# A change to a kernel

A Trainium2 kernel in raw Bass. Each change is traced through the code before it is run; then its result is given, and at the end why.

## The reference

~~~python
import numpy as np
import jax
import jax.numpy as jnp
def _softmax(x, axis=-1):
    return jax.nn.softmax(x, axis=axis)
def _gelu(x):
    return jax.nn.gelu(x, approximate=True)
def _silu(x):
    return jax.nn.silu(x)
def _sigmoid(x):
    return jax.nn.sigmoid(x)
def _layernorm(x, axis=-1, eps=1e-05):
    m = jnp.mean(x, axis=axis, keepdims=True)
    v = jnp.var(x, axis=axis, keepdims=True)
    return (x - m) / jnp.sqrt(v + eps)
def _scatter_add(tgt, idx, src, axis=0):
    return tgt.at[idx].add(src)
def _segment_sum(src, seg, n):
    return jax.ops.segment_sum(src, seg, n)
kernel_name = 'mk_macaron_d1_jaxref_r8_b718cc'
def setup_inputs(seed: int=0):
    np.random.seed(seed)
    _w = jnp.asarray
    def _L0_attn_setup():
        import jax, jax.numpy as jnp
        import numpy as np
        import math
        D_MODEL = 128
        N_HEADS = 16
        D_HEAD = D_MODEL // N_HEADS
        MAX_SEQ_LEN = 256
        BASE = 10000.0
        def _rope_tables(L):
            pos = jnp.arange(L, dtype=jnp.float32)[:, None]
            freqs = jnp.exp(-math.log(BASE) * jnp.arange(0, D_HEAD, 2, dtype=jnp.float32) / D_HEAD)
            angles = pos * freqs
            return (jnp.sin(angles), jnp.cos(angles))
        def _apply_rope(x, sin, cos):
            s = sin[None, :, None, :]
            c = cos[None, :, None, :]
            x_even, x_odd = (x[..., ::2], x[..., 1::2])
            rot_even = x_even * c - x_odd * s
            rot_odd = x_even * s + x_odd * c
            return jnp.stack([rot_even, rot_odd], axis=-1).reshape(x.shape)
        key = jax.random.key(seed)
        k0, k1, k2, k3, k4 = jax.random.split(key, 5)
        B, L = (2, 256)
        scale = 1.0 / math.sqrt(D_MODEL)
        return {'x': jax.random.normal(k0, (B, L, D_MODEL), dtype=jnp.float32), 'W_q': jax.random.normal(k1, (D_MODEL, D_MODEL), dtype=jnp.float32) * scale, 'W_k': jax.random.normal(k2, (D_MODEL, D_MODEL), dtype=jnp.float32) * scale, 'W_v': jax.random.normal(k3, (D_MODEL, D_MODEL), dtype=jnp.float32) * scale, 'W_o': jax.random.normal(k4, (D_MODEL, D_MODEL), dtype=jnp.float32) * scale}
    _L0_attn_in = _L0_attn_setup()
    def _L0_ffn_setup():
        import jax, jax.numpy as jnp
        import numpy as np
        B, S, H, F, E = (1, 256, 128, 256, 8)
        def _swiglu(x, wg, wu, wd):
            return jax.nn.silu(x @ wg.T) * (x @ wu.T) @ wd.T
        key = jax.random.key(seed)
        ks = jax.random.split(key, 8)
        sc = 1.0 / np.sqrt(H)
        scf = 1.0 / np.sqrt(F)
        return {'hidden_states': jax.random.normal(ks[0], (B, S, H), jnp.float32), 'gate_w': jax.random.normal(ks[1], (E, H), jnp.float32) * sc, 'shared_gate': jax.random.normal(ks[2], (F, H), jnp.float32) * sc, 'shared_up': jax.random.normal(ks[3], (F, H), jnp.float32) * sc, 'shared_down': jax.random.normal(ks[4], (H, F), jnp.float32) * scf, 'r_gate': jax.random.normal(ks[5], (E, F, H), jnp.float32) * sc, 'r_up': jax.random.normal(ks[6], (E, F, H), jnp.float32) * sc, 'r_down': jax.random.normal(ks[7], (E, H, F), jnp.float32) * scf}
    _L0_ffn_in = _L0_ffn_setup()
    _d = {'L0_attn_x': _L0_attn_in['x'], 'L0_attn_W_q': _L0_attn_in['W_q'], 'L0_attn_W_k': _L0_attn_in['W_k'], 'L0_attn_W_v': _L0_attn_in['W_v'], 'L0_attn_W_o': _L0_attn_in['W_o'], 'L0_ffn_gate_w': _L0_ffn_in['gate_w'], 'L0_ffn_shared_gate': _L0_ffn_in['shared_gate'], 'L0_ffn_shared_up': _L0_ffn_in['shared_up'], 'L0_ffn_shared_down': _L0_ffn_in['shared_down'], 'L0_ffn_r_gate': _L0_ffn_in['r_gate'], 'L0_ffn_r_up': _L0_ffn_in['r_up'], 'L0_ffn_r_down': _L0_ffn_in['r_down']}
    _x0 = _d['L0_attn_x']
    _d['L0_attn_x'] = jax.random.normal(jax.random.fold_in(jax.random.key(seed), 1), (8, 256, 128), dtype=_x0.dtype)
    del _x0
    return _d
def reference(L0_attn_x, L0_attn_W_q, L0_attn_W_k, L0_attn_W_v, L0_attn_W_o, L0_ffn_gate_w, L0_ffn_shared_gate, L0_ffn_shared_up, L0_ffn_shared_down, L0_ffn_r_gate, L0_ffn_r_up, L0_ffn_r_down):
    def _L0_attn_ref(x, W_q, W_k, W_v, W_o):
        import jax, jax.numpy as jnp
        import numpy as np
        import math
        D_MODEL = 128
        N_HEADS = 16
        D_HEAD = D_MODEL // N_HEADS
        MAX_SEQ_LEN = 256
        BASE = 10000.0
        def _rope_tables(L):
            pos = jnp.arange(L, dtype=jnp.float32)[:, None]
            freqs = jnp.exp(-math.log(BASE) * jnp.arange(0, D_HEAD, 2, dtype=jnp.float32) / D_HEAD)
            angles = pos * freqs
            return (jnp.sin(angles), jnp.cos(angles))
        def _apply_rope(x, sin, cos):
            s = sin[None, :, None, :]
            c = cos[None, :, None, :]
            x_even, x_odd = (x[..., ::2], x[..., 1::2])
            rot_even = x_even * c - x_odd * s
            rot_odd = x_even * s + x_odd * c
            return jnp.stack([rot_even, rot_odd], axis=-1).reshape(x.shape)
        B, L, _ = x.shape
        sin, cos = _rope_tables(L)
        q = (x @ W_q.T).reshape(B, L, N_HEADS, D_HEAD)
        k = (x @ W_k.T).reshape(B, L, N_HEADS, D_HEAD)
        v = (x @ W_v.T).reshape(B, L, N_HEADS, D_HEAD)
        q = _apply_rope(q, sin, cos)
        k = _apply_rope(k, sin, cos)
        scores = jnp.einsum('blhd,bshd->bhls', q, k) / math.sqrt(D_HEAD)
        weights = jax.nn.softmax(scores, axis=-1)
        out = jnp.einsum('bhls,bshd->blhd', weights, v).reshape(B, L, D_MODEL)
        return out @ W_o.T
    def _L0_ffn_ref(hidden_states, gate_w, shared_gate, shared_up, shared_down, r_gate, r_up, r_down):
        import jax, jax.numpy as jnp
        import numpy as np
        B, S, H, F, E = (1, 256, 128, 256, 8)
        def _swiglu(x, wg, wu, wd):
            return jax.nn.silu(x @ wg.T) * (x @ wu.T) @ wd.T
        b, s, h = hidden_states.shape
        x = hidden_states.reshape(-1, h)
        shared_out = _swiglu(x, shared_gate, shared_up, shared_down)
        logits = x @ gate_w.T
        top_id = jnp.argmax(logits, axis=-1)
        score = jax.nn.sigmoid(jnp.max(logits, axis=-1))
        xs = x * score[:, None]
        def body(acc, ws):
            wg, wu, wd, e = ws
            xe = jnp.where((top_id == e)[:, None], xs, 0.0)
            return (acc + _swiglu(xe, wg, wu, wd), None)
        acc0 = jnp.zeros_like(x)
        routed_out, _ = jax.lax.scan(body, acc0, (r_gate, r_up, r_down, jnp.arange(E)))
        return (shared_out + routed_out).reshape(b, s, h)
    x = L0_attn_x
    x = x + 0.5 * _L0_ffn_ref(_layernorm(x, axis=-1), L0_ffn_gate_w, L0_ffn_shared_gate, L0_ffn_shared_up, L0_ffn_shared_down, L0_ffn_r_gate, L0_ffn_r_up, L0_ffn_r_down)
    x = x + _L0_attn_ref(_layernorm(x, axis=-1), L0_attn_W_q, L0_attn_W_k, L0_attn_W_v, L0_attn_W_o)
    x = x + 0.5 * _L0_ffn_ref(_layernorm(x, axis=-1), L0_ffn_gate_w, L0_ffn_shared_gate, L0_ffn_shared_up, L0_ffn_shared_down, L0_ffn_r_gate, L0_ffn_r_up, L0_ffn_r_down)
    return x
_drawn_inputs = setup_inputs
def setup_inputs(seed=0):
    import zlib
    import numpy as np
    out = dict(_drawn_inputs(seed))
    spreads = {}
    factors = {}
    for name, (base, spread) in spreads.items():
        noise = np.random.default_rng([zlib.crc32(name.encode()), seed]).standard_normal(out[name].shape)
        drawn = base * np.exp(spread * noise) if base else spread * noise
        out[name] = jnp.asarray(drawn.astype(out[name].dtype))
    for name, factor in factors.items():
        out[name] = (out[name] * factor).astype(out[name].dtype)
    return out
~~~

## The kernel

This version passes the check below. Parts that the changes do not touch are left out, as marked.

~~~python
from contextlib import ExitStack
import concourse.bass as bass
from concourse import mybir
from concourse.alu_op_type import AluOpType as ALU
import numpy as np
ACT = mybir.ActivationFunctionType
AX = mybir.AxisListType
F32 = mybir.dt.float32
BF16 = mybir.dt.bfloat16
I32 = mybir.dt.int32
U32 = mybir.dt.uint32
P = 128
D = 128
B, L = 8, 256
H, DH = 16, 8
F = 256
E = 8
N = B * L
TILES = N // P
CHUNK = 4
CHUNKS = TILES // CHUNK
SLOT_TILES = TILES + E - 1
FIRST = (4, 12)
# ... lines 24 to 29 stand in the diff
PIECES = [(0, 2), (2, 4), (4, 8), (8, 12), (12, 14), (14, TILES)]
LOAD_OF = [k for k, (j0, j1) in enumerate(LOADS) for j in range(j0, j1)]
ROW = D + 1
EPS = 1e-5
KROWS = 64
MCOL = 6 * DH
QUADS = H // 4
def build(nc, x_in, wqkv_in, wo_in, wgate_in, shgu_in, shdn_in, rgu_in, rdn_in, tab_in, tabb_in, out):
    ctx = ExitStack()
    with ctx:
        def sb(name, shape, dt):
            return ctx.enter_context(nc.sbuf_tensor(name, shape, dt))
        def sem(name):
            return ctx.enter_context(nc.semaphore(name))
        def sems(name, n):
            return [sem(f"{name}{i}") for i in range(n)]
        x = sb("x", [P, TILES, D], F32)
        wqkv = sb("wqkv", [D, 3 * D], F32)
# ... lines 48 to 50 left out
        shdn = sb("shdn", [P, 2, D], F32)
# ... lines 52 to 65 left out
        tile_row = tab[:, o:o + SLOT_TILES]
        o += SLOT_TILES
# ... lines 68 to 97 left out
        ended = sb("ended", [1, SLOT_TILES, 3 * E], F32)
        expertf = sb("expertf", [1, SLOT_TILES], F32)
        expert = sb("expert", [1, SLOT_TILES], I32)
        xs = sb("xs", [P, TILES, ROW], F32)
        sgate = sb("sgate", [P, 2, 512], F32)
        sh = sb("sh", [P, 2, 2, 512], F32)
        xg = sb("xg", [P, SLOT_TILES, ROW], F32)
        spare = sb("spare", [P, SLOT_TILES], I32)
# ... lines 106 to 109 left out
        ys = sb("ys", [P, SLOT_TILES, D], F32)
        yg = xs[:, :, 0:D]
        xs_dram = nc.dram_tensor("xs_sorted", (SLOT_TILES * P, ROW), F32, kind="Internal").ap()
        xs_slots = xs_dram.rearrange("(j p) d -> p j d", p=P)
        y_dram = nc.dram_tensor("y_by_token", (N + SLOT_TILES * P, D), F32, kind="Internal").ap()
        stats2 = sb("stats2", [P, 2, 6], F32)
        meanvar2 = sb("meanvar2", [P, 2, 2, 2], F32)
        rstd2 = sb("rstd2", [P, 2, 2], F32)
        xn2 = sb("xn2", [P, 2, 2, D], F32)
        xnT2 = sb("xnT2", [D, 2, L], F32)
        rc = sb("rc", [P, 2, 2 * D], F32)
        rs = sb("rs", [P, 2, 2 * D], F32)
        rot = sb("rot", [P, 2, 2 * D], F32)
        rem = sb("rem", [P, 2, 2 * D], F32)
        parts = [sb(f"parts{u}", [P, 2, 2, H, KROWS], BF16) for u in range(2)]
        qT = [sb(f"qT{u}", [P, H // 2, L], BF16) for u in range(2)]
        kT = [sb(f"kT{u}", [P, H // 2, 2, L], BF16) for u in range(2)]
        vstage = sb("vstage", [P, 2, 2, D], F32)
        vx = [sb(f"vx{u}", [P, 2, H, 32], F32) for u in range(2)]
        negmax = sb("negmax", [P, 2, 2, H], F32)
        mrem = sb("mrem", [P, 2, H // 2], F32)
        probs = sb("probs", [P, 8, 2 * L], F32)
        pvs = sb("pvs", [P, 2, L], F32)
        rden = sb("rden", [P, 16, 2], F32)
        oatt = sb("oatt", [P, 2, D], F32)
# ... lines 135 to 141 stand in the diff
        def logits_of(n, b):
            s = STEP[n][b]
            return logits_bank[n][b][:, 0:(s.stop - s.start) * E]
        def turned_bank(n, c):
            return bank[2 * n + c % 2]
        x_loaded = sems("x_loaded", CHUNKS)
        gate_loaded = sem("gate_loaded")
        tab_loaded, shw_loaded, rw_loaded, aw_loaded = (sem(n) for n in ("tab_loaded", "shw_loaded", "rw_loaded", "aw_loaded"))
        consts_set, slots_set, slots_cleared = sem("consts_set"), sem("slots_set"), sem("slots_cleared")
        ln_stats, ln_rstd, xn_ready = sem("ln_stats"), sem("ln_rstd"), sem("xn_ready")
        xT_filled, xT_copied = sem("xT_filled"), sem("xT_copied")
        lg_filled = sem("lg_filled")
        top_ready, tanh_ready, score_ready, onehot_ready = (sem(n) for n in ("top_ready", "tanh_ready", "score_ready", "onehot_ready"))
        rank_filled, slot_ready = sem("rank_filled"), sem("slot_ready")
        xs_ready, scattered = sems("xs_ready", 2), sems("scattered", 2)
        expert_ready = sem("expert_ready")
        sg_filled, su_filled, ssilu, sh_ready, sy_filled, sy_added = (sem(n) for n in ("sg_filled", "su_filled", "ssilu", "sh_ready", "sy_filled", "sy_added"))
        xg_loaded = sems("xg_loaded", len(LOADS))
        gT_filled, gT_copied, gu_filled, rsilu, rh_ready = (sem(n) for n in ("gT_filled", "gT_copied", "gu_filled", "rsilu", "rh_ready"))
        hT_filled, hT_copied, ry_filled, ys_ready = (sem(n) for n in ("hT_filled", "hT_copied", "ry_filled", "ys_ready"))
        y_scattered, y_loaded = sems("y_scattered", 2), sems("y_loaded", len(PIECES))
        ffn_added, out_stored = sem("ffn_added"), sem("out_stored")
        dve_step, pool_step = sem("dve_step"), sem("pool_step")
        uses = ["qa", "ka", "qkv0", "qkv1", "back", "mb", "qb", "kb", "oT", "wo", "ma", "xT"]
        lag = dict(qa=1, ka=1, qkv0=2, qkv1=2, back=-1, mb=0, qb=1, kb=1, oT=-1, wo=-1, ma=1, xT=3)
        filled = {n: sem("filled_" + n) for n in uses}
        emptied = {n: sem("emptied_" + n) for n in uses}
        a_stats, a_rstd, a_xn = sem("a_stats"), sem("a_rstd"), sem("a_xn")
        roped, rotated, part1, rem_ready, part2, part3, vx_ready = (sem(n) for n in ("roped", "rotated", "part1", "rem_ready", "part2", "part3", "vx_ready"))
        s_filled, s_reduced, m_split = sem("s_filled"), sem("s_reduced"), sem("m_split")
# ... lines 172 to 178 stand in the diff
            def note(self, ins):
                ins.then_inc(self.s, 1)
                self.n += 1
            def link(self, ins):
                ins.then_inc(self.s, 1)
                self.n += 1
                self.eng.wait_ge(self.s, self.n)
        HH = H // 2
        AHEAD = 4
        class Turn:
            def __init__(self, i):
                self.i, self.u, self.v = i, i % 2, 1 - i % 2
                has = lambda k: 0 <= i + k < B
                self.e, self.m, self.pr, self.nx, self.nx2, self.f = (has(k) for k in (0, 1, 2, 3, 4, -1))
            def unit(self, n):
                k = n + H - HH + AHEAD
                b, half, k = (self.i + k // H, k % H // HH, k % HH)
                return (b, half, k) if 0 <= b < B else None
# ... lines 197 to 201 left out
        def attention(turn, i0=-2):
            for i in range(i0, B + 1):
                turn(Turn(i))
        def routed(turn):
            for j in range(-1, SLOT_TILES + 1):
                turn(j, j % 2, lambda d, j=j: 0 <= j + d < SLOT_TILES)
        block = ctx.enter_context(nc.Block())
        @block.sync
        def _(sp):
            xv = x_in.rearrange("p (c i d) -> c p i d", i=CHUNK, d=D)
            sp.dma_start(x[:, 0:CHUNK, :], xv[0]).then_inc(x_loaded[0], 16)
            sp.dma_start(x[:, CHUNK:2 * CHUNK, :], xv[1]).then_inc(x_loaded[1], 16)
            sp.dma_start(tab[:], tab_in).then_inc(tab_loaded, 16)
            sp.dma_start(tabb[:], tabb_in).then_inc(tab_loaded, 16)
            sp.dma_start(wgate[:], wgate_in).then_inc(gate_loaded, 16)
            for c in range(2, CHUNKS):
                sp.dma_start(x[:, c * CHUNK:(c + 1) * CHUNK, :], xv[c]).then_inc(x_loaded[c], 16)
# ... lines 219 to 225 stand in the diff
            sp.dma_start(wo[:], wo_in).then_inc(aw_loaded, 16)
            for n in range(2):
                for k, (j0, j1) in enumerate(LOADS):
                    if k == 0:
                        sp.wait_ge(scattered[0], 16 * sum(FIRST[:n + 1]))
                    if j0 == (0, SURE)[n]:
                        sp.wait_ge(scattered[1], 16 * sum(TILES - f for f in FIRST[:n + 1]))
                    sp.dma_start(xg[:, j0:j1, :], xs_slots[:, j0:j1, :]).then_inc(xg_loaded[k], 16)
                if n == 0:
                    for k in range(len(LOADS)):
                        sp.wait_ge(xg_loaded[k], 16)
                    sp.dma_start(xs_slots[:, :, D:ROW].bitcast(I32), spare[:].unsqueeze(2), allow_slow_non_contiguous=True).then_inc(slots_cleared, 16)
                yv = y_dram[0:N, :].rearrange("(p i) d -> p i d", i=TILES)
                for k, (i0, i1) in enumerate(PIECES):
                    if i0 == 0:
                        sp.wait_ge(y_scattered[0], 16 * sum(HOME[:n + 1]))
                    if i0 == FIRST[n]:
                        sp.wait_ge(y_scattered[1], 16 * sum(SLOT_TILES - h for h in HOME[:n + 1]))
                    sp.dma_start(yg[:, i0:i1, :], yv[:, i0:i1, :]).then_inc(y_loaded[k], 16)
            ov = out.rearrange("p (i d) -> p i d", d=D)
            for i0, i1 in PIECES:
                sp.wait_ge(ffn_added, TILES + i1)
                sp.dma_start(ov[:, i0:i1, :], x[:, i0:i1, :]).then_inc(out_stored, 16)
            sp.wait_ge(out_stored, 16 * len(PIECES))
        @block.gpsimd
        def _(pool):
            g = nc.gpsimd
            st = Steps(pool, pool_step)
            g.memset(neghalf[:], -0.5).then_inc(consts_set, 1)
            pool.wait_ge(consts_set, 1)
# ... lines 256 to 259 left out
                g.tensor_tensor(rstd[:, s], rstd[:, s], neghalf[:, s], ALU.pow).then_inc(ln_rstd, 1)
            def scatter(n, b, tiles):
                pool.wait_ge(slot_ready, 2 * n + b + 1)
                pool.wait_ge(slots_cleared, 16 * (n + 1))
                first = STEP[n][b].start
                done = sum(STEP[m][b].stop - STEP[m][b].start for m in range(n))
                for i in tiles:
                    pool.wait_ge(xs_ready[b], done + i - first + 1)
                    g.indirect_dma_start(
                        xs_dram, bass.IndirectOffsetOnAxis(ap=slot[:, i:i + 1], axis=0), xs[:, i, :], None,
                        bounds_check=SLOT_TILES * P - 1, oob_is_err=False).then_inc(scattered[b], 16)
            def scatter_results(n):
                for j in range(SLOT_TILES):
                    pool.wait_ge(xg_loaded[LOAD_OF[j]], 16 * (n + 1))
                    pool.wait_ge(ys_ready, n * SLOT_TILES + j + 1)
                    g.indirect_dma_start(
                        y_dram, bass.IndirectOffsetOnAxis(ap=xg[:, j, D:ROW].bitcast(U32), axis=0), ys[:, j, :], None,
                        bounds_check=N + SLOT_TILES * P - 1, oob_is_err=False).then_inc(y_scattered[int(j >= HOME[n])], 16)
# ... lines 278 to 284 stand in the diff
            scatter(0, 1, range(FIRST[0], TILES))
            pool.wait_ge(fills_set, 4)
            for u in range(2):
                v5 = vx[u][:].rearrange("p t (f s g) c -> p (t f) s g c", f=2, s=2)
                for s_ in range(2):
                    g.memset(v5[:, :, s_, :, 16 + s_:17 + s_], 1.0).then_inc(consts_set, 1)
                g.memset(parts[u][:, :, 1, :, MCOL:MCOL + 3], 1.0).then_inc(consts_set, 1)
            def turn(T, piece=None):
                i, u, v = T.i, T.u, T.v
                def split_max(b, half):
                    w, h0 = b % 2, half * HH
                    if b == 0:
                        pool.wait_ge(m_split, 1)
                    pool.wait_ge(s_reduced, H * b + HH * half + HH)
                    m = negmax[:, w, :, h0:h0 + HH]
                    mc = [parts[w][:, :, 0, h0:h0 + HH, MCOL + k] for k in range(3)]
                    st.link(g.tensor_copy(mc[0], m))
                    st.link(g.tensor_tensor(mrem[:], m, mc[0], ALU.subtract))
# ... lines 303 to 307 left out
                def rotate(t):
                    pool.wait_ge(roped, 2 * (i + 2) + t + 1)
                    g.tensor_tensor(rot[:, t, :], rc[:, t, :], rs[:, t, :], ALU.add).then_inc(rotated, 1)
# ... lines 311 to 378 left out
            scatter(1, 0, range(BEFORE_RSTD))
            ffn_rstd(1, CHUNKS - 1)
            scatter(1, 0, range(BEFORE_RSTD, FIRST[1]))
# ... lines 382 to 384 left out
        def _(act):
# ... lines 386 to 396 left out
            def ffn(n):
                def silu(c):
# ... lines 399 to 401 left out
                    for k in range(2):
                        ins = a.activation(sgate[:, k, :], gate_bank[k][:], ACT.Silu)
# ... lines 404 to 426 left out
                r = n * SLOT_TILES
# ... lines 428 to 448 left out
            def attention_turn(T, piece=None):
# ... lines 450 to 455 left out
                def copy_keys(half, k):
# ... lines 457 to 459 left out
                    ins = a.copy(kT[v][64 * k:64 * k + 64, 4 * half:4 * half + 4, k, :], src[64 * k:64 * k + 64])
                    if k:
                        ins.then_inc(emptied[name], 1)
                    elif i == -1 and half == 0:
                        ins.then_inc(keys_half, 1)
# ... lines 465 to 520 left out
            act.wait_ge(consts_set, 1)
# ... lines 522 to 532 left out
        def _(dve):
            v_ = nc.vector
            st = Steps(dve, dve_step)
            def normalise(o_, x_, mv, r_):
                return v_.tensor_scalar(o_, x_, mv, r_, ALU.subtract, ALU.mult)
# ... lines 538 to 556 left out
            def choose(n, b):
# ... lines 558 to 566 left out
                st.link(v_.tensor_tensor(is_top[:, s, :], is_top[:, s, :], em8, ALU.mult))
# ... lines 568 to 570 left out
            def weigh(n, b):
                s = STEP[n][b]
                dve.wait_ge(tanh_ready, 2 * n + b + 1)
                v_.tensor_scalar(score[:, s], tanh_half[:, s], 0.5, 0.5, ALU.mult, ALU.add).then_inc(score_ready, 1)
            def place_pages(n, b):
# ... lines 576 to 579 left out
                if b == 0:
                    count = ranks[:, FIRST[n], :].unsqueeze(1).unsqueeze(3).to_broadcast([P, 2, E, 16])
                    st.link(v_.tensor_tensor(over[:], count, limits.unsqueeze(2).to_broadcast([P, 2, E, 16]), ALU.is_ge))
                    st.link(v_.tensor_reduce(pages[:, 1:3, :], over[:], AX.X, ALU.add))
                    st.note(v_.tensor_tensor(moved[:, 0, :, E:2 * E], pages_to_start[:, :, E:2 * E], by_e(pages[:, 1, :], E), ALU.mult))
                    st.link(v_.tensor_tensor(moved[:, 1], pages_to_start, by_e(flat(pages[:, 1:3, :]), 2 * E), ALU.mult))
                    st.link(v_.tensor_reduce(starts[:, 1:3, :], moved[:], AX.X, ALU.add))
                    st.note(v_.scalar_tensor_tensor(out=limit[:, 1:3, :], in0=pages[:, 1:3, :], scalar=float(P), in1=starts[:, 1:3, :], op0=ALU.mult, op1=ALU.add))
                else:
                    count = ranks[:, TILES, :].unsqueeze(2).to_broadcast([P, E, 16])
                    st.link(v_.tensor_tensor(over[:, 0], count, limits[:, 1, :].unsqueeze(1).to_broadcast([P, E, 16]), ALU.is_ge))
                    st.link(v_.tensor_reduce(pages[:, 3, :], over[:, 0], AX.X, ALU.add))
                    st.link(v_.tensor_tensor(moved[:, 1], pages_to_start, by_e(flat(pages[:, 2:4, :]), 2 * E), ALU.mult))
                    st.link(v_.tensor_reduce(starts[:, 3, :], moved[:, 1], AX.X, ALU.add))
                    st.note(v_.scalar_tensor_tensor(out=limit[:, 3, :], in0=pages[:, 3, :], scalar=float(P), in1=starts[:, 3, :], op0=ALU.mult, op1=ALU.add))
                lo = 1 + b
                st.link(v_.tensor_tensor(further[:], starts[:, lo + 1, :], starts[:, lo, :], ALU.subtract))
            def place_rows(n, b):
# ... lines 598 to 602 left out
                st.link(v_.tensor_tensor(slot8[:, s, :], ranks[:, s, :], by_tile(starts[:, lo, :]), ALU.add))
                st.link(v_.tensor_tensor(past[:, s, :], slot8[:, s, :], by_tile(limit[:, lo, :]), ALU.is_ge))
                st.link(v_.tensor_tensor(past[:, s, :], past[:, s, :], by_tile(further[:]), ALU.mult))
                st.link(v_.tensor_tensor(slot8[:, s, :], slot8[:, s, :], past[:, s, :], ALU.add))
                st.link(v_.tensor_tensor(slot8[:, s, :], slot8[:, s, :], onehot[:, s, :], ALU.mult))
                st.link(v_.tensor_reduce(slotf[:, s], slot8[:, s, :], AX.X, ALU.add))
# ... lines 609 to 612 left out
            def find_experts(n):
                st.link(v_.tensor_tensor(ended[:], flat_limit.unsqueeze(1).to_broadcast([1, SLOT_TILES, 3 * E]),
                                         tile_row[0:1, :].unsqueeze(2).to_broadcast([1, SLOT_TILES, 3 * E]), ALU.is_le))
                st.link(v_.tensor_reduce(expertf[:], ended[:], AX.X, ALU.add))
                st.link(v_.tensor_copy(expert[:], expertf[:]))
                v_.tensor_scalar(expert[:], expert[:], E - 1, None, ALU.bitwise_and).then_inc(expert_ready, 1)
            def make_slots():
                dve.wait_ge(tab_loaded, 32)
                v_.tensor_copy(xg[:, :, D].bitcast(I32), spare_no).then_inc(slots_set, 1)
                v_.tensor_copy(spare[:], spare_no)
                v_.tensor_copy(xs[:, :, D].bitcast(I32), token_no)
            flat_limit = limit[0:1, 1:4, :].rearrange("p s e -> p (s e)")
            def ffn(n):
                def shared_hidden(c):
                    k0 = n * CHUNKS + c
                    dve.wait_ge(ssilu, 2 * k0 + 2)
                    if k0 >= 2:
                        dve.wait_ge(sy_filled, k0 - 1)
                    for k in range(2):
                        dve.wait_ge(su_filled, 2 * k0 + k + 1)
                        ins = v_.tensor_tensor(sh[:, c % 2, k, :], sgate[:, k, :], up_bank[k][:], ALU.mult)
                    ins.then_inc(sh_ready, 1)
                def shared_add(c):
# ... lines 636 to 642 stand in the diff
                    make_slots()
                    moments(n, 2)
                    normalise_chunk(n, 1)
                    moments(n, 3)
                    choose(n, 0)
                    normalise_chunk(n, 2)
                    weigh(n, 0)
                    normalise_chunk(n, 3)
                    place(n, 0)
                    choose(n, 1)
                    weigh(n, 1)
                    place(n, 1)
                    shared_hidden(0)
                    shared_hidden(1)
                    shared_add(0)
                else:
                    moments(n, CHUNKS - 1)
                    shared_hidden(0)
                    normalise_chunk(n, CHUNKS - 1)
                    shared_hidden(1)
                    shared_add(0)
                    choose(n, 1)
# ... lines 665 to 674 stand in the diff
                r = n * SLOT_TILES
                def turn(j, u, has):
                    if has(1):
                        dve.wait_ge(rsilu, r + j + 2)
                        if r + j >= 1:
                            dve.wait_ge(hT_filled, r + j)
                        v_.tensor_tensor(rh[:, 1 - u, :], rsg[:, 1 - u, :], gu_bank[1 - u][:, F:2 * F], ALU.mult).then_inc(rh_ready, 1)
                    if has(-1):
                        dve.wait_ge(ry_filled, r + j)
                        v_.tensor_copy(ys[:, j - 1, :], ry_bank[:, 0:D]).then_inc(ys_ready, 1)
                    if n == 0:
                        beside_routed(j)
                routed(turn)
                if n:
                    for k in range(len(PIECES)):
                        add_experts(n, k)
            def add_experts(n, k):
                i0, i1 = PIECES[k]
                if i0 == 0:
                    dve.wait_ge(sy_added, CHUNKS * (n + 1))
                dve.wait_ge(y_loaded[k], 16 * (n + 1))
                v_.scalar_tensor_tensor(out=x[:, i0:i1, :], in0=yg[:, i0:i1, :], scalar=0.5, in1=x[:, i0:i1, :],
                                        op0=ALU.mult, op1=ALU.add).then_inc(ffn_added, i1 - i0)
            def turn(T, piece=None):
# ... lines 699 to 711 left out
                def rope(t):
# ... lines 713 to 721 left out
                    v_.tensor_tensor(heads(rc[:, t, :]), heads(qk), cos[:, t, :].unsqueeze(1).to_broadcast([P, 2 * H, DH]), ALU.mult)
                    for odd in range(2):
                        ins = v_.tensor_tensor(pairs(rs[:, t, :])[:, :, :, odd], pairs(qk)[:, :, :, 1 - odd],
                                               sn[:, :, odd].unsqueeze(1).to_broadcast([P, 2 * H, DH // 2]), ALU.mult)
# ... lines 726 to 739 left out
                def divide():
# ... lines 741 to 746 left out
                    for k in range(2):
                        ins = v_.tensor_tensor(ov[:, :, k], bk[:, :, :, k * DH:(k + 1) * DH],
                                               rv[:, :, :, k].unsqueeze(3).to_broadcast([P, 4, 4, DH]), ALU.mult)
# ... lines 750 to 755 left out
                def add_attention():
                    dve.wait_ge(filled["wo"], i)
                    v_.tensor_tensor(tile(2 * (i - 1), 2), work[uses.index("wo") % 2][:, 0:L], tile(2 * (i - 1), 2), ALU.add).then_inc(emptied["wo"], 1)
# ... lines 759 to 772 left out
                def rotate(t):
                    dve.wait_ge(roped, t + 1)
                    v_.tensor_tensor(rot[:, t, :], rc[:, t, :], rs[:, t, :], ALU.add).then_inc(rotated, 1)
# ... lines 776 to 810 left out
                def copy_keys():
                    dve.wait_ge(filled["ka"], 1)
                    src = work[uses.index("ka") % 2][:].bitcast(BF16).rearrange("p (r s) -> p r s", r=4)
                    v_.tensor_copy(kT[0][64:128, 0:4, 1, :], src[64:128]).then_inc(emptied["ka"], 1)
# ... lines 815 to 878 left out
                if j == 17:
                    turn(Turn(-3), "normalise")
                if j == 18:
                    turn(Turn(-3), "turned")
                    turn(Turn(-2), "normalise")
                if j == 20:
                    turn(Turn(-2), "rotate 0")
                if j == 21:
                    turn(Turn(-2), "rotate 1")
            v_.memset(zero[:], 0.0).then_inc(zero_set, 1)
            st.note(v_.memset(moved[:, 0, :, 0:E], 0.0))
            st.link(v_.memset(xg[:], 0.0))
            moments(0, 0)
            ffn(0)
            attention(turn)
            ffn(1)
        @block.tensor
        def _(pe):
# ... lines 897 to 902 stand in the diff
                    pe.wait_ge(xT_copied, n * CHUNKS + c - 1)
                for i in range(CHUNK):
                    ins = t_.transpose(turned_bank(n, c)[:, i * P:(i + 1) * P], xn[:, c * CHUNK + i, :], ident)
                ins.then_inc(xT_filled, 1)
            def logits(n, c):
                if n == 0 and c == 0:
                    pe.wait_ge(gate_loaded, 16)
                pe.wait_ge(xT_copied, n * CHUNKS + c + 1)
                b = int(c * CHUNK >= FIRST[n])
                for i in range(c * CHUNK, (c + 1) * CHUNK):
                    at = (i - STEP[n][b].start) * E
                    ins = mm(logits_of(n, b)[:, at:at + E], xnT[:, i * P:(i + 1) * P], wgate[:])
                if (c + 1) * CHUNK == STEP[n][b].stop:
                    ins.then_inc(lg_filled, 1)
            def count(n, b):
                pe.wait_ge(onehot_ready, 2 * n + b + 1)
                if b:
                    pe.wait_ge(slot_ready, 2 * n + 1)
                oh = onehotb[:]
                s = STEP[n][b]
                mm(rank[:, s.start * E:s.stop * E], upper, oh[:, s, :].rearrange("p i e -> p (i e)"), start=(b == 0), stop=False, skip_group_check=True)
                for i in range(s.start, s.stop):
                    w = TILES - i
                    ins = mm(rank[:, (i + 1) * E:].rearrange("p (i e) -> p i e", e=E), onesb,
                             oh[:, i:i + 1, :].to_broadcast([P, w, E]), start=False, stop=(i == s.stop - 1), skip_group_check=True)
                ins.then_inc(rank_filled, 1)
            def shared_gate(n, c, halves=range(2)):
                k0 = n * CHUNKS + c
                if k0:
                    pe.wait_ge(ssilu, 2 * k0)
                for k in halves:
                    ins = mm(gate_bank[k][:], shgu[:, k * P:(k + 1) * P], xnT[:, c * 512:(c + 1) * 512])
                if k:
                    ins.then_inc(sg_filled, 1)
            def shared_up(n, c):
                k0 = n * CHUNKS + c
                if k0:
                    pe.wait_ge(sh_ready, k0)
                for k in range(2):
                    mm(up_bank[k][:], shgu[:, F + k * P:F + (k + 1) * P], xnT[:, c * 512:(c + 1) * 512]).then_inc(su_filled, 1)
# ... lines 943 to 953 stand in the diff
                r = n * SLOT_TILES
                def turn_g(j):
                    if j < 2 or LOAD_OF[j] != LOAD_OF[j - 1]:
                        pe.wait_ge(xg_loaded[LOAD_OF[j]], 16 * (n + 1))
                    if r + j >= 2:
                        pe.wait_ge(gT_copied, r + j - 1)
                    t_.transpose(gT_bank[j % 2][:, 0:P], xg[:, j, 0:D], ident).then_inc(gT_filled, 1)
# ... lines 961 to 971 stand in the diff
                    pe.wait_ge(shw_loaded, 32)
                    shared_gate(n, 0, [0])
                    count(n, 1)
                    shared_gate(n, 0, [1])
                    shared_up(n, 0)
                    shared_gate(n, 1)
                    shared_up(n, 1)
                    shared_down(n, 0)
                    shared_gate(n, 2)
                else:
                    pe.wait_ge(emptied["wo"], B)
                    shared_gate(n, 1)
                    shared_up(n, 1)
                    turn_chunk(n, CHUNKS - 1)
                    shared_down(n, 0)
                    logits(n, CHUNKS - 1)
                    shared_gate(n, 2)
                    count(n, 1)
                shared_up(n, 2)
# ... lines 991 to 1004 stand in the diff
                def turn(j, u, has):
                    if has(1):
                        pe.wait_ge(gT_copied, r + j + 2)
                        if r + j >= 1:
                            pe.wait_ge(rh_ready, r + j)
                        mm(gu_bank[1 - u][:], xgT[:, 1 - u, :], rgu[:, bass.ds(experts[j + 1] * (2 * F), 2 * F)]).then_inc(gu_filled, 1)
                    if has(3):
                        turn_g(j + 3)
                    if has(0):
                        pe.wait_ge(rh_ready, r + j + 1)
                        if r + j >= 1:
                            pe.wait_ge(hT_copied, r + j)
                        for k in range(2):
                            ins = t_.transpose(hT_bank[:, k * P:(k + 1) * P], rh[:, u, k * P:(k + 1) * P], ident)
                        ins.then_inc(hT_filled, 1)
                    if has(-1):
                        v = 1 - u
# ... lines 1022 to 1024 left out
                        for k in range(2):
                            ins = mm(ry_bank[:, 0:D], rhT[:, v, k, :], rdn[:, bass.ds(experts[j - 1] * (2 * D) + k * D, D)], start=(k == 0), stop=(k == 1))
                        ins.then_inc(ry_filled, 1)
                    if n == 0 and j == 18:
                        pe.wait_ge(sy_added, CHUNKS)
# ... lines 1030 to 1039 left out
            def attention_turn(T, piece=None):
                i, u, v = T.i, T.u, T.v
                def work_bank(name):
# ... lines 1043 to 1049 left out
                    if i == -1:
                        before_, seq = {"qa": ("qkv0", 0), "ka": ("xT", 1), "qb": ("qa", 0), "kb": ("ka", 0)}[name]
                        pe.wait_ge(emptied[before_], seq + 1)
                        if before_ == "ka":
                            pe.wait_ge(keys_half, 1)
# ... lines 1055 to 1063 left out
                def turn_parts(name):
# ... lines 1065 to 1067 left out
                    for pair in range(4):
                        for t in range(2):
                            h = h0 + 2 * pair
                            at = (2 * pair + t) * P
                            ins = t_.transpose(to[:, at:at + P], parts[w][:, t, q, h:h + 2, :].rearrange("p a c -> p (a c)"), identb)
                    ins.then_inc(filled[name], 1)
                def scores(b, half, k):
                    w, h0, at = b % 2, half * HH // 2, H * b + HH * half + k
                    if k == 0:
                        for name in (("qa", "ka"), ("qb", "kb"))[half]:
                            pe.wait_ge(emptied[name], b + 1)
                        if b == 0 and half == 0:
                            pe.wait_ge(keys_half, 1)
# ... lines 1081 to 1083 left out
                    mm(sbank[k % 2][:], qT[w][:, h0 + pair, t * P:(t + 1) * P],
                       kT[w][:, h0 + pair, :, :].rearrange("p a s -> p (a s)")).then_inc(s_filled, 1)
                def scores_t(h):
# ... lines 1087 to 1092 left out
                    for k in range(2):
                        ins = mm(stbank[st_bank(i, h)][:, k * L:(k + 1) * L], kT[u][:, h // 2, h % 2, k * P:(k + 1) * P], qT[u][:, h // 2, :])
                    ins.then_inc(st_filled, 1)
                def values(b, k):
# ... lines 1097 to 1102 left out
                    for c in range(2):
                        for g in range(4):
                            h = 4 * k + g
                            ins = mm(pvbank[32 * g:32 * g + 32, f_ * L:(f_ + 1) * L], vx[b % 2][:, c, h, :],
                                     probs[:, h % 8, c * L:(c + 1) * L], start=(s2 == 0 and c == 0), stop=(s2 == 1 and c == 1))
                    ins.then_inc(pv_done, 1)
                def project(t):
# ... lines 1110 to 1112 left out
                    mm(w[:, 0:3 * D], xnT2[:, u, t * P:(t + 1) * P], wqkv[:]).then_inc(filled[f"qkv{t}"], 1)
                def turn_back():
                    w = work_bank("back")
                    pe.wait_ge(pv_copied, i)
                    for c in range(4):
                        ins = t_.transpose(w[:, c * P:(c + 1) * P], pvs[:, c % 2, (c // 2) * P:(c // 2 + 1) * P], ident)
                    ins.then_inc(filled["back"], 1)
                def turn_out():
                    w = work_bank("oT")
                    pe.wait_ge(emptied["back"], i)
                    for t in range(2):
                        ins = t_.transpose(w[:, t * P:(t + 1) * P], oatt[:, t, :], ident)
                    ins.then_inc(filled["oT"], 1)
                def project_out():
                    w = work_bank("wo")
                    pe.wait_ge(emptied["oT"], i)
                    for t in range(2):
                        ins = mm(w[:, t * P:(t + 1) * P], oT[:, t * P:(t + 1) * P], wo[:])
                    ins.then_inc(filled["wo"], 1)
                def turn_normalised():
                    w = work_bank("xT")
                    pe.wait_ge(a_xn, 2 * (i + 3) + 2)
                    for t in range(2):
                        ins = t_.transpose(w[:, t * P:(t + 1) * P], xn2[:, v, t, :], ident)
# ... lines 1137 to 1149 left out
                for n in range(H):
# ... lines 1151 to 1162 left out
                    if i == B - 1 and n == 14:
                        count(1, 0)
# ... lines 1165 to 1188 left out
                        turn_parts("mb")
                    if n == 6 and T.e:
                        values(i, 0)
                    if n == (5 if i == -1 else 7) and T.m:
                        turn_parts("qb")
                    if n == (5 if i == -1 else 8) and T.m:
                        turn_parts("kb")
                    if n == 9 and T.f:
                        turn_out()
                    if n == 10 and T.e:
                        values(i, 1)
                    if n == 12 and T.f:
                        project_out()
                    if n == (11 if i == -1 else 14) and T.m:
                        pe.wait_ge(m_split, 2 * (i + 1) + 1)
                        turn_parts("ma")
                    if n == 14 and T.nx and i >= 0:
                        turn_normalised()
# ... lines 1207 to 1212 stand in the diff
            attention(attention_turn)
            ffn(1)
TAB_COLS = P + 4 * DH + 4 * E + 2 * E * E + E + SLOT_TILES + TILES + SLOT_TILES
TABB_COLS = 3 * P
def tables():
    f = np.float32
    freqs = np.exp((-np.log(10000.0)).astype(f) * np.arange(0, DH, 2, dtype=f) / f(DH)).astype(f)
    angle = (np.arange(L, dtype=f)[:, None] * freqs).astype(f)
    by_tile = lambda a: a.reshape(2, P, DH).transpose(1, 0, 2).reshape(P, 2 * DH)
    cos = by_tile(np.repeat(np.cos(angle), 2, axis=1))
    sin = by_tile(np.stack([-np.sin(angle), np.sin(angle)], axis=-1))
    row = lambda a: np.tile(np.asarray(a, f).reshape(1, -1), (P, 1))
    ones = np.ones((E, E))
    tab = np.concatenate([np.eye(P, dtype=f), cos, sin, row([np.arange(1, 17) * P, np.arange(16) * P + 1]),
                          row(P * np.concatenate([np.triu(ones, 1), np.tril(ones, -1)], axis=1)), row(np.arange(E) - E),
                          row(np.arange(SLOT_TILES) * P), np.arange(N, dtype=f).reshape(P, TILES), N + np.arange(SLOT_TILES * P, dtype=f).reshape(-1, P).T], axis=1)
    tabb = np.concatenate([np.eye(P), np.triu(np.ones((P, P)), 1), np.ones((P, P))], axis=1)
    return np.ascontiguousarray(tab, f), tabb
def kernel(L0_attn_x, L0_attn_W_q, L0_attn_W_k, L0_attn_W_v, L0_attn_W_o, L0_ffn_gate_w, L0_ffn_shared_gate,
# ... lines 1232 to 1238 left out
    arrays = {
# ... lines 1240 to 1244 left out
        "shdn": np.transpose(np.reshape(np.transpose(L0_ffn_shared_down), (2, P, D)), (1, 0, 2)),
# ... lines 1246 to 1257 left out
~~~

## The check

Each version is built for the chip and then run in the instruction-level simulator with its race detector on. The run must end, and the outputs must be finite and agree with the reference within bounds. A version can fail by a data race, a semaphore race, a deadlock, NaN or inf, wrong values, a read of memory that it has not written, or a refusal by the build. The simulator fills memory that was never written with NaN and refuses most reads of bytes that still belong to an earlier tile. The race detector takes semaphore waits and drains, with what follows from them, as order. Queue order serves between TensorE's matmuls and transposes, except in the row-tile case below; on another engine it does not order a compute instruction's write after an earlier compute instruction's read, whatever the distance. It also counts as data races, when nothing orders them, two engines on one PSUM bank and 32-partition quadrant, reads included; two matmuls from different row tiles of one tiling mode into one bank and quadrant; and two Pool instructions in which different Q7 cores both read or both write the same 16 partitions, the cores being counted from each operand's start partition. A wait on an engine's compute instruction covers its earlier compute instructions. Most reads of SBUF or PSUM bytes last written under another tensor's name are refused, padding included.

## Change 1, to the kernel above

~~~diff
--- before.py
+++ after.py
@@ -24,6 +24,7 @@
 STEP = [(slice(0, f), slice(f, TILES)) for f in FIRST]
 BEFORE_RSTD = 3
 HELD = 4
+IDLE_PRODUCTS = 16
 SURE = FIRST[1] - (E - 1)
 LOADS = [(0, 2), (2, SURE), (SURE, 8), (8, 12), (12, 16), (16, 20), (20, SLOT_TILES)]
 HOME = [f + E - 1 for f in FIRST]
@@ -135,7 +136,7 @@
         oT = sb("oT", [D, L], F32)
         bank = [ctx.enter_context(nc.psum_tensor(f"bank{i}", [P, 512], F32)) for i in range(8)]
         work, sbank, stbank, pvbank = bank[0:2], bank[2:4], bank[4:7], bank[7]
-        gate_bank, up_bank, down_bank, rank_bank = bank[4:6], bank[6:8], bank[1], bank[2]
+        gate_bank, up_bank, down_bank, rank_bank = bank[4:6], bank[6:8], (bank[1], bank[0]), bank[2]
         gT_bank, gu_bank, hT_bank, ry_bank = bank[4:6], bank[6:8], bank[3], bank[2]
         logits_bank = ((bank[3], bank[7]), (bank[3], bank[0]))
         rank = rank_bank[:, 0:(TILES + 1) * E]
@@ -172,7 +173,7 @@
         st_filled, exp_done, pv_done, pv_copied = sem("st_filled"), sem("exp_done"), sem("pv_done"), sem("pv_copied")
         o_ready = sem("o_ready")
         zero_set, fills_set = sem("zero_set"), sem("fills_set")
-        keys_half = sem("keys_half")
+        keys_half, keys_cleared = sem("keys_half"), sem("keys_cleared")
         class Steps:
             def __init__(self, eng, s):
                 self.eng, self.s, self.n = eng, s, 0
@@ -219,7 +220,7 @@
             sp.dma_start(shgu[:], shgu_in).then_inc(shw_loaded, 16)
             sp.dma_start(shdn[:], shdn_in).then_inc(shw_loaded, 16)
             sp.wait_ge(slots_set, 1)
-            sp.dma_start(xs_slots, xg[:]).then_inc(slots_cleared, 16)
+            sp.dma_start(xs_dram.rearrange("(p j) d -> p j d", j=SLOT_TILES), xg[:]).then_inc(slots_cleared, 16)
             sp.dma_start(rgu[:], rgu_in).then_inc(rw_loaded, 16)
             sp.dma_start(rdn[:], rdn_in).then_inc(rw_loaded, 16)
             sp.dma_start(wqkv[:], wqkv_in).then_inc(aw_loaded, 16)
@@ -278,7 +279,7 @@
                     if n == 0:
                         beside_routed(j)
             for u in range(2):
-                g.memset(kT[u][:].bitcast(F32), 0.0).then_inc(consts_set, 1)
+                g.memset(kT[u][:].bitcast(F32), 0.0).then_inc(keys_cleared, 1)
             for c in range(CHUNKS):
                 ffn_rstd(0, c)
             scatter(0, 0, range(FIRST[0]))
@@ -636,7 +637,7 @@
                     dve.wait_ge(sy_filled, n * CHUNKS + c + 1)
                     s = slice(c * CHUNK, (c + 1) * CHUNK)
                     xc = x[:, s, :].rearrange("p i d -> p (i d)")
-                    v_.scalar_tensor_tensor(out=xc, in0=down_bank[:], scalar=0.5, in1=xc, op0=ALU.mult, op1=ALU.add).then_inc(sy_added, 1)
+                    v_.scalar_tensor_tensor(out=xc, in0=down_bank[c % 2][:], scalar=0.5, in1=xc, op0=ALU.mult, op1=ALU.add).then_inc(sy_added, 1)
                 if n == 0:
                     moments(n, 1)
                     normalise_chunk(n, 0)
@@ -665,10 +666,10 @@
                     weigh(n, 1)
                     place_pages(n, 1)
                 shared_hidden(2)
+                find_experts(n)
                 if n:
                     place_rows(n, 1)
                 shared_add(1)
-                find_experts(n)
                 shared_hidden(3)
                 shared_add(2)
                 shared_add(3)
@@ -897,6 +898,10 @@
             t_ = nc.tensor
             def mm(o_, l, r, start=True, stop=True, **k):
                 return t_.matmul(o_, l, r, start=start, stop=stop, **k)
+            def idle_products(count):
+                zeros = kT[0][:, 0, :, :].rearrange("p a s -> p (a s)")
+                for k in range(count):
+                    mm(bank[7][:], zeros[:, 0:P], zeros)
             def turn_chunk(n, c):
                 pe.wait_ge(xn_ready, (n * CHUNKS + c + 1) * CHUNK)
                 if c >= 2:
@@ -943,11 +948,11 @@
             def shared_down(n, c):
                 k0 = n * CHUNKS + c
                 pe.wait_ge(sh_ready, k0 + 1)
-                if k0:
-                    pe.wait_ge(sy_added, k0)
+                if c >= 2:
+                    pe.wait_ge(sy_added, k0 - 1)
                 for i in range(CHUNK):
                     for k in range(2):
-                        ins = mm(down_bank[:, i * P:(i + 1) * P], sh[:, c % 2, k, i * P:(i + 1) * P], shdn[:, k, :],
+                        ins = mm(down_bank[c % 2][:, i * P:(i + 1) * P], sh[:, c % 2, k, i * P:(i + 1) * P], shdn[:, k, :],
                                  start=(k == 0), stop=(k == 1))
                 ins.then_inc(sy_filled, 1)
             def ffn(n):
@@ -961,11 +966,15 @@
                 if n == 0:
                     pe.wait_ge(tab_loaded, 32)
                     turn_chunk(n, 0)
+                    idle_products(3)
                     logits(n, 0)
                     turn_chunk(n, 1)
+                    idle_products(3)
                     logits(n, 1)
                     count(n, 0)
+                    idle_products(1)
                     turn_chunk(n, 2)
+                    idle_products(2)
                     turn_chunk(n, 3)
                     logits(n, 2)
                     logits(n, 3)
@@ -991,14 +1000,14 @@
                 shared_down(n, 1)
                 shared_gate(n, 3)
                 shared_up(n, 3)
+                pe.wait_ge(expert_ready, n + 1)
+                pe.load(expert_regs, expert[0:1, :])
+                experts = [t_.snap(r_, min_val=0, max_val=E - 1) for r_ in expert_regs]
                 shared_down(n, 2)
                 if n:
                     pe.wait_ge(ssilu, 2 * CHUNKS * (n + 1))
                     turn_g(0)
                     turn_g(1)
-                pe.wait_ge(expert_ready, n + 1)
-                pe.load(expert_regs, expert[0:1, :])
-                experts = [t_.snap(r_, min_val=0, max_val=E - 1) for r_ in expert_regs]
                 shared_down(n, 3)
                 if n == 0:
                     pe.wait_ge(rw_loaded, 32)
@@ -1207,6 +1216,8 @@
                     if n == 15 and T.e:
                         values(i, 2)
             expert_regs = [pe.alloc_register(f"expert{k}") for k in range(SLOT_TILES)]
+            pe.wait_ge(keys_cleared, 1)
+            idle_products(IDLE_PRODUCTS)
             ffn(0)
             for s_ in (gT_copied, rh_ready, hT_copied, ys_ready):
                 pe.wait_ge(s_, SLOT_TILES)
~~~

### Trace

1. The hunks, in order.
 - `IDLE_PRODUCTS = 16`, a Python constant.
 - `down_bank` goes from bank[1] to the pair (bank[1], bank[0]).
 - New semaphore `keys_cleared`.
 - The DMA that clears `xs_dram` changes from row j*128+p to row p*23+j; source `xg` [128, 23, 129].
 - The two `kT` memsets on Pool increment `keys_cleared` instead of `consts_set`.
 - `shared_add` reads `down_bank[c % 2]`.
 - `find_experts(n)` moves ahead of `place_rows(1, 1)` and `shared_add(1)`.
 - New helper `idle_products`: matmuls from `kT[0]` into bank[7].
 - `shared_down` waits on `sy_added` only for c >= 2, value k0-1, and writes `down_bank[c % 2]`.
 - Idle products 3, 3, 1, 2 go between the steps of `ffn(0)` on TensorE.
 - The expert wait, load and snap move before `shared_down(n, 2)`.
 - TensorE begins with `pe.wait_ge(keys_cleared, 1)` and 16 idle products.

2. `down_bank`, chunk reuse. `shared_down(n, c)` for c=2 waits `sy_added` >= 4n+1, which is the add of chunk 0, the last reader of bank[1]. For c=3 it waits 4n+2, the add of chunk 1 from bank[0]. For c=0 and 1 there is no wait. At n=0, bank[1] last held turned chunk 3 and bank[0] chunk 2; `logits(0, 3)` waited `xT_copied` >= 4, so both are drained. At n=1, `pe.wait_ge(emptied["wo"], B)` covers bank[1] ("wo" has index 9, odd). Bank[0] last held "oT" (index 8) and `project_out` waits `emptied["oT"]`. Both are closed.

3. Does bank[0] clash with the logits of n=1? `logits_bank[1][1]` is bank[0], written by `logits(1, 3)`. `shared_down(1, 1)` writes the same bank later. Between them stands `count(1, 1)` with `pe.wait_ge(onehot_ready, 4)`. The onehot comes from `is_top`, which `choose(1, 1)` derives from the logits; some of those lines are left out, but the derived result cannot precede the reading of the logits, and a wait on a DVE instruction covers earlier ones. This closes. After `ffn(0)`, attention work in banks 0 and 1 follows `pe.wait_ge(sy_added, CHUNKS)` at j == 18; the DVE's first "normalise" piece for it comes at j == 17.

4. Deadlock around the moved load? TensorE at n=0: gate 3, up 3 (waits `sh_ready` >= 3), then `expert_ready` >= 1. DVE: `shared_hidden(2)`, which gives `sh_ready` 3, then `find_experts`, whose printed lines wait only on DVE links. Then add(1) needs `sy_filled` 2, already issued by down(0, 1). Hidden(3) needs `sy_filled` >= 2. Down(0, 2) needs `sh_ready` 3 and `sy_added` 1; down(0, 3) needs `sh_ready` 4 and `sy_added` 2. Add(2) and add(3) follow. No cycle. At n=1 the `sh_ready`, `sy_filled` and `sy_added` values shift by 4, `expert_ready` goes to 2, and the listed steps keep their order.

5. Does the earlier `find_experts(1)` read a finished `limit`? `place_pages(1, 1)` writes `limit[:, 3, :]` with `st.note`, then `st.link` on `further` waits for a count above it. That wait covers the write. `place_rows` only reads `limit` in the printed lines. Closed.

6. Clearing layout. `xg[p, j, D]` holds N + 128j + p; row 23p+j now receives it. The map (p, j) to row is one-to-one over 2944 rows and the spare numbers stay distinct, at most N+2943, inside the bounds check. Spare rows of `y_dram` are never read, since `yv` takes 0:N. The first 128 columns are zero. `scatter` still waits `slots_cleared`. The Trainium skill's DMA page warns that repeated scatter indices in one DMA lose data; none repeat here. Closed.

7. Semaphores. `consts_set` loses two increments: 1 + 2*3 = 7 remain. The printed waits on it ask for 1 on Pool and ACT, both met by the `neghalf` memset. Any wait in a left-out line is not judged. `keys_cleared` reaches 1 at the memset of `kT[0]`. Each Q7 core works its instructions in order and completion joins all eight, so the second memset cannot supply the first count.

8. The operands of the idle matmuls. `zeros` is `kT[0][:, 0]` flattened to [128, 512] BF16; stationary [128, 128], moving [128, 512], output [128, 512] F32, exactly one bank. Legal. The bytes were zeroed under the name `kT0`, and the wait orders the read. Later writers of `kT[0]` in the printed copies wait `filled["ka"]` from later TensorE work. Closed.

9. Who else owns bank[7] while these matmuls run? `up_bank[1]` is bank[7], first written by `shared_up(0, 0)`, after all idle products. `pvbank` is later still. But `logits_bank = ((bank[3], bank[7]), (bank[3], bank[0]))` makes bank[7] the logits bank of n=0, b=1. Does a live logit sit there during an idle product?
 TensorE order in `ffn(0)`:
 - 16 idle, turn 0, 3 idle: bank[7] holds nothing needed.
 - `logits(0, 0)`: b = int(0 >= 4) = 0, bank[3]. Safe.
 - turn 1, 3 idle: still safe.
 - `logits(0, 1)`: b = int(4 >= 4) = 1. For i = 4..7, `at` = (i-4)*8 = 0, 8, 16, 24. Bank[7] columns 0..31 now hold the logits of tiles 4 to 7. (c+1)*4 = 8 differs from stop 16, so `lg_filled` is not raised.
 - `count(0, 0)`, then `idle_products(1)`: `mm(bank[7][:], zeros[:, 0:P], zeros)` with default start=True.

10. What does that product do? The Trainium skill's PSUM page states that a matmul with `first_mm` clears the bits of the bank and overwrites its output elements. The product of zeros is 0.0 over all 512 columns, columns 0..31 included. The later `idle_products(2)` repeats it. `logits(0, 2)` then writes columns 32..63 and `logits(0, 3)` columns 64..95, then raises `lg_filled`. Nothing writes columns 0..31 again. Could `choose(0, 1)` have taken them earlier? It serves slice 4:16, whose logits are completed and signalled only after chunk 3, so there is no earlier signal for chunk 1.

11. Consequence. For 4*128 = 512 tokens (tiles 4..7) all eight logits are 0.0. The maximum is 0 and every expert ties. Through the `em8` product (index minus 8) one fixed expert, presumably 0, takes them all, with score sigmoid(0) = 0.5. The reference sends them to their argmax expert with a larger score. The page counts still fit: `limits` covers 16 pages of 128 per expert, and 23 slot tiles bound any distribution. So indices stay in bounds and values stay finite.

12. Is there a detector complaint at that spot instead? Both writers are TensorE full-array matmuls in queue order, not different row tiles. No reader of bank[7] runs between them. Nothing is flagged, and nothing is unwritten: the zeros are valid data.

13. Weighing. Banks 0 and 1, the moved load, the clearing layout and the new semaphore close. The overwrite of bank[7] is certain on every schedule, because one in-order queue produces it. A quarter of the tokens get a wrong expert and score in the first FFN, scaled only by 0.5, and attention spreads the error. The forecast is a finite output that disagrees with the reference.

Verdict before the run: it gives wrong values (chance of passing: 3 in 100).

### Result

The version gave wrong values.

~~~text
output 0 (8, 256, 128): relative error 9.521e-02 (under 2e-2 is asked for); farthest at (3, 53, 37): 1.0460093021392822 for 2.558119773864746
~~~

## Trying a fix

Steps 9 to 11 found this fault: the idle products zero tiles 4 to 7's logits in bank[7], so output 0 misses 2e-2 with relative error 9.521e-02. A repair can give the products a bank holding no live value; bank[6] is free until shared_up(0, 0).

~~~diff
--- before.py
+++ after.py
@@ -902,5 +902,5 @@
                 zeros = kT[0][:, 0, :, :].rearrange("p a s -> p (a s)")
                 for k in range(count):
-                    mm(bank[7][:], zeros[:, 0:P], zeros)
+                    mm(bank[6][:], zeros[:, 0:P], zeros)
             def turn_chunk(n, c):
                 pe.wait_ge(xn_ready, (n * CHUNKS + c + 1) * CHUNK)
~~~

In the first ffn the turned chunks use bank[0] and bank[1], the ranks bank[2], the logits bank[3] and bank[7]. Nothing printed reads bank[6] before shared_up(0, 0), whose start=True products overwrite the zeros in TensorE queue order. Counts and space stay unchanged, and the first run reached its comparison without a deadlock or race report. The remaining risk is a left-out use of bank[6], or a small second error hidden by the first. Chance of passing: 94 in 100.

The patched version passed the check.

The run confirms that with `bank[6]` as output the outputs meet the bounds and the detector reports nothing; the patched version was not run on a chip. The patch cures the fault and gives up no part of the change: every idle product stays, with no added wait. By the printed lines `bank[4]` or `bank[5]` would also serve, since `shared_gate(0, 0, [0])` comes after the last idle product; neither was run. The other hunks passed together and were not tested alone.

## Why change 1 failed

The rule is on the Trainium skill's PSUM page: a matmul with `first_mm` overwrites the elements it outputs. Before the change, `ffn(0)` put no other writer into the logits' columns of bank[7] between `logits(0, 1)` and the rise of `lg_filled`, so they survived until they were read. By the same page a chip would lose the logits too; no chip run is shown.

The trace in hindsight. Steps 9 and 10 decided it, and the patched version, which differs only in the products' bank, passes. The farthest element agrees: position 53 of batch 3 likely lies in tile 6, the left-out `tile` helper aside. Step 10's "Nothing writes columns 0..31 again" is false as worded: `shared_up(0, 0)` later writes bank[7] as `up_bank[1]`. It follows `count(0, 1)`, which waits for the onehot, so the argument stands for the time before `choose(0, 1)` reads. Step 11's "with a larger score" is not certain for every token, since a maximum logit may be negative. Its tie outcome ("presumably 0") is a guess resting on left-out lines of `choose`. Step 13's "A quarter of the tokens get a wrong expert and score" is too strong: a quarter lose their logits, but those whose argmax is the expert that wins the tie keep the right expert. Step 8 says that the printed copies into `kT[0]` wait for `filled["ka"]`, but that wait is printed only for the DVE's `copy_keys`; the wait of ACT's `copy_keys`, which also writes the second half, stands in left-out lines. The passing run reports no fault in the parts that steps 2 to 8 closed, but proves none of those arguments by itself.

To carry over. When filler matmuls are added to a TensorE stream, list every alias of their output bank and check that at each insertion point none holds a result, partly filled or complete, that is still to be read or accumulated onto, since queue order can, as here, make the overwrite legal and silent.
